# A change to a kernel

A Trainium2 kernel in Tile for eight cores. Each change is traced through the code before it is run; then its result is given, and at the end why.

## The inputs

From the reference program:

~~~python
kernel_name = 'mk_xattn_ffn_d1_seqx_r8_bac557'
~~~

The reference program's inputs, by name, type and shape, before any split over the cores:

~~~text
x: bfloat16 [16, 56, 512]
ctx_4096: bfloat16 [16, 1500, 512]
L0_xattn_Wq: bfloat16 [512, 512]
L0_xattn_bq: bfloat16 [512]
L0_xattn_Wk: bfloat16 [512, 512]
L0_xattn_bk: bfloat16 [512]
L0_ffn_gate_w: bfloat16 [16, 512]
L0_ffn_bias: bfloat16 [16]
L0_ffn_Wg: bfloat16 [16, 256, 512]
L0_ffn_Wu: bfloat16 [16, 256, 512]
L0_ffn_Wd: bfloat16 [16, 512, 256]
L0_ffn_Sg: bfloat16 [256, 512]
L0_ffn_Su: bfloat16 [256, 512]
L0_ffn_Sd: bfloat16 [512, 256]
~~~

## The kernel

This version passes the check below.

~~~python
from concourse import bass, mybir
BF = mybir.dt.bfloat16
F32 = mybir.dt.float32
I32 = mybir.dt.int32
ACTF = mybir.ActivationFunctionType
ALU = mybir.AluOpType
AX = mybir.AxisListType
ENG = mybir.EngineType
GROUP = [list(range(8))]
SHARD = ("core_a", "core_b", "hbm")
T = 56
NT = 12
FULL = 11
REST = 92
EPS = 1e-5
def input_shard_spec():
    return {
        "x": (SHARD, None, None),
        "ctx_4096": (SHARD, None, None),
        "L0_ffn_Wg": (SHARD, None, None),
        "L0_ffn_Wu": (SHARD, None, None),
        "L0_ffn_Wd": (SHARD, None, None),
    }
def kernel(tc, ins, outs):
    nc = tc.nc
    out = outs[0]
    x, ctx = ins["x"], ins["ctx_4096"]
    Wq, bq, Wk = ins["L0_xattn_Wq"], ins["L0_xattn_bq"], ins["L0_xattn_Wk"]
    gw, gb = ins["L0_ffn_gate_w"], ins["L0_ffn_bias"]
    Wg, Wu, Wd = ins["L0_ffn_Wg"], ins["L0_ffn_Wu"], ins["L0_ffn_Wd"]
    Sg, Su, Sd = ins["L0_ffn_Sg"], ins["L0_ffn_Su"], ins["L0_ffn_Sd"]
    with tc.sbuf_pool(name="sb", bufs=1) as sb, tc.sbuf_pool(name="wk", bufs=3) as wk, \
            tc.psum_pool(name="ptr", bufs=4) as ptr, tc.psum_pool(name="ps", bufs=2) as pS, \
            tc.psum_pool(name="pc", bufs=2) as pC:
        def st(shape, dt, name):
            return sb.tile(shape, dt, name=name)
        def bank(pool, name, dt=F32):
            return pool.tile([128, 512 if dt == F32 else 1024], dt, name=name, tag="t")
        xall = [st([128, 8, 4, T], BF, f"xall{b}") for b in range(2)]
        cwall = [st([128, 8, T], BF, f"cwall{b}") for b in range(2)]
        recv0 = st([128, 8, 4, T], BF, "recv0")
        recv1 = [st([128, 8, 2, T], BF, f"recv1{h}") for h in range(2)]
        gat0 = st([T, 8, 512], BF, "gat0")
        gat1 = [st([T, 8, 256], BF, f"gat1{h}") for h in range(2)]
        nc.scalar.preload_act_table_set("natural_log_exp_and_others")
        epst = st([128, 1], F32, "epst")
        onesb = st([128, 128], BF, "onesb")
        meanb = st([128, 128], BF, "meanb")
        ident = st([128, 128], BF, "ident")
        hot = st([128, 16, 128], BF, "hot")
        diag = [st([128, T], BF, f"diag{b}") for b in range(2)]
        scx = [st([T, 20], F32, f"scx{b}") for b in range(2)]
        nc.vector.memset(onesb[:], 1.0)
        nc.vector.memset(epst[:], EPS)
        nc.gpsimd.affine_select(out=ident[:], in_=onesb[:], pattern=[[-1, 128]], compare_op=ALU.is_equal, fill=0.0, base=0, channel_multiplier=1)
        nc.vector.memset(meanb[:], 1.0 / 512)
        nc.gpsimd.memset(hot[:], 1.0)
        for b in range(2):
            nc.vector.memset(diag[b][:], 0.0)
            nc.vector.memset(cwall[b][:], 0.0)
            nc.vector.memset(scx[b][:], 1e30)
        nc.gpsimd.affine_select(out=hot[:], in_=hot[:], pattern=[[-1, 16], [0, 128]], compare_op=ALU.is_equal, fill=0.0, base=0, channel_multiplier=1)
        sel = st([128, 2, 128], BF, "sel")
        pid = nc.gpsimd.partition_id()
        nc.gpsimd.tensor_copy(sel[:], hot[:, bass.ds(pid * 2, 2), :])
        xs = st([112, 512], BF, "xs")
        nc.sync.dma_start(out=xs[:], in_=x[:, :, :].rearrange("b t d -> (b t) d"))
        wq = st([128, 4, 512], BF, "wq")
        nc.sync.dma_start(out=wq[:], in_=Wq[:, :].rearrange("(k p) d -> p k d", p=128))
        wkk = st([128, 4, 512], BF, "wkk")
        nc.sync.dma_start(out=wkk[:], in_=Wk[:, :].rearrange("(k p) d -> p k d", p=128))
        cx = []
        for b in range(2):
            c = st([128, NT, 512], BF, f"cx{b}")
            main = ctx[b, 0:FULL * 128, :].rearrange("(p i) d -> p i d", i=FULL)
            r0 = FULL * 128
            for lo, hi in ((0, 3), (3, 5), (5, 7), (7, 9), (9, 11)):
                nc.sync.dma_start(out=c[:, lo + 1:hi + 1, :], in_=main[:, lo:hi, :])
                if lo == 0:
                    nc.sync.dma_start(out=c[0:80, 0, :], in_=ctx[b, r0:r0 + 80, :])
                    nc.sync.dma_start(out=c[80:92, 0, :], in_=ctx[b, r0 + 80:r0 + 92, :])
            cx.append(c)
        bqT = st([128, 4], BF, "bqT")
        nc.scalar.dma_start(out=bqT[:], in_=bq[:].rearrange("(k p) -> p k", p=128))
        gws = st([16, 512], BF, "gws")
        nc.scalar.dma_start(out=gws[:], in_=gw[:, :])
        gbb = st([T, 16], BF, "gbb")
        nc.scalar.dma_start(out=gbb[:], in_=gb[:].rearrange("(o e) -> o e", o=1).to_broadcast((T, 16)))
        wraw = {}
        for e in range(2):
            for nm, w in (("g", Wg), ("u", Wu)):
                t = st([128, 2, 512], BF, f"w{nm}{e}")
                nc.sync.dma_start(out=t[:], in_=w[e].rearrange("(i p) h -> p i h", p=128))
                wraw[nm, e] = t
        for e in range(2):
            t = st([128, 4, 256], BF, f"wd{e}")
            nc.sync.dma_start(out=t[:], in_=Wd[e].rearrange("(k p) i -> p k i", p=128))
            wraw["d", e] = t
        for nm, w in (("g", Sg), ("u", Su)):
            t = st([128, 2, 512], BF, f"s{nm}")
            nc.sync.dma_start(out=t[:], in_=w[:, :].rearrange("(i p) h -> p i h", p=128))
            wraw[nm, 2] = t
        t = st([128, 4, 256], BF, "sd")
        nc.sync.dma_start(out=t[:], in_=Sd[:, :].rearrange("(k p) i -> p k i", p=128))
        wraw["d", 2] = t
        flip = [0]
        def evac(dst, src, on=None):
            flip[0] ^= 1
            if on == "v" or on is None and flip[0]:
                nc.vector.tensor_copy(dst, src)
            else:
                nc.scalar.copy(dst, src)
        def transposes(dst, srcs, rows=128, on=None):
            ps = bank(ptr, "tr", BF)
            v = ps[:, 0:len(srcs) * rows].rearrange("p (n r) -> p n r", r=rows)
            for i, s in enumerate(srcs):
                nc.tensor.transpose(v[:, i, :], s, ident[0:rows, 0:rows])
            evac(dst, v, on)
        with tc.collective(replica_groups=GROUP, sems=10, shared_outs=[
                xall[0][:], xall[1][:], cwall[0][0:16], cwall[1][0:16], recv0[:], recv1[0][:], recv1[1][:], gat0[:], gat1[0][:], gat1[1][:]]) as cc, \
                tc.manual_schedule(engines={ENG.PE, ENG.Activation, ENG.DVE}):
            sems = list(cc.sems)
            bs = st([112, 6], F32, "bs1")
            mv = st([112, 2], F32, "mv1")
            nc.vector.bn_stats(bs[:], xs[:])
            nc.vector.bn_aggr(mv[:], bs[:])
            rs = st([112, 1], F32, "rs1")
            nc.scalar.activation(rs[:], mv[:, 1:2], ACTF.Ln, bias=epst[0:112])
            nc.scalar.activation(rs[:], rs[:], ACTF.Exp, scale=-0.5)
            xn = st([112, 512], BF, "xn1")
            nc.vector.tensor_scalar(xn[:], xs[:], mv[:, 0:1], rs[:], ALU.subtract, ALU.mult)
            scr = bank(pC, "scr")
            def warm(n):
                for _ in range(n):
                    nc.tensor.matmul(scr[:], onesb[:], onesb[:].unsqueeze(1).to_broadcast((128, 4, 128)), start=True, stop=True)
            warm(5)
            warm(4)
            xnT = st([128, 4, 112], BF, "xnT1")
            transposes(xnT[:], [xn[:, k * 128:(k + 1) * 128] for k in range(4)], 112, "v")
            wqT = st([128, 4, 512], BF, "wqT")
            for d in range(4):
                transposes(wqT[:, :, d * 128:(d + 1) * 128], [wq[:, d, k * 128:(k + 1) * 128] for k in range(4)], on="vs"[d % 2])
            cT = [st([128, NT, 4, 128], BF, f"cT{b}") for b in range(2)]
            rows = [REST] + [128] * FULL
            def ctx_tile(b, j, on):
                r = rows[j]
                ps = bank(ptr, "tr", BF)
                v = ps[:, 0:512].rearrange("p (k r) -> p k r", k=4)
                for k in range(4):
                    nc.tensor.transpose(v[:, k, 0:r], cx[b][0:r, j, k * 128:(k + 1) * 128], ident[0:r, 0:r])
                evac(cT[b][:, j, :, 0:r], v[:, :, 0:r], on)
            def project(dst, w, src, scale=None):
                for h in range(2):
                    P = bank(pC, "pq")
                    for d in (2 * h, 2 * h + 1):
                        o = P[:, (d % 2) * 112:(d % 2 + 1) * 112]
                        for k in range(4):
                            nc.tensor.matmul(o, w[:, k, d * 128:(d + 1) * 128], src[:, k, :], start=(k == 0), stop=(k == 3))
                    v = P[:, 0:224].rearrange("p (k t) -> p k t", k=2)
                    o = dst[:, 2 * h:2 * h + 2]
                    if scale is None:
                        nc.vector.tensor_tensor(o, v, bqT[:, 2 * h:2 * h + 2].unsqueeze(2).to_broadcast((128, 2, 112)), ALU.add)
                    elif h == 0:
                        nc.vector.tensor_scalar(o, v, scale, None, ALU.mult)
                    else:
                        nc.scalar.activation(o, v, ACTF.Copy, scale=scale)
            qT = st([128, 4, 112], BF, "qT")
            project(qT, wqT, xnT)
            ctx_tile(0, 1, "v")
            ctx_tile(0, 2, "s")
            ctx_tile(0, 3, "v")
            q2 = st([128, 4, 112], BF, "q2")
            project(q2, wkk, qT, 512.0 ** -0.5)
            S = {}
            pm = [[st([128, T], BF, f"pm{b}{h}") for h in range(2)] for b in range(2)]
            def score(b, *js):
                for j in js:
                    h = j // 6
                    first = j in (1, 6)
                    if first:
                        S[b, h] = bank(pS, f"S{b}{h}")
                    o = (j % 6) * T
                    for k in range(4):
                        nc.tensor.matmul(S[b, h][0:rows[j], o:o + T], cT[b][:, j, k, 0:rows[j]], q2[:, k, b * T:(b + 1) * T],
                                         start=(first and k == 0), stop=False, skip_group_check=True)
            def tile_max(b, h, lo, hi, dst):
                nc.vector.tensor_reduce(dst[:], S[b, h][:, lo * T:hi * T].rearrange("p (i t) -> p t i", t=T), AX.X, ALU.max)
            def max_first(b):
                tile_max(b, 0, 1, 6, pm[b][0])
                nc.vector.tensor_tensor(pm[b][0][0:REST], pm[b][0][0:REST], S[b, 0][0:REST, 0:T], ALU.max)
            def max_rest(b):
                tile_max(b, 1, 0, 6, pm[b][1])
                nc.vector.tensor_tensor(pm[b][0][:], pm[b][0][:], pm[b][1][:], ALU.max)
            def max_second(b):
                tile_max(b, 1, 0, 4, pm[b][1])
                nc.vector.tensor_tensor(pm[b][0][:], pm[b][0][:], pm[b][1][:], ALU.max)
            def max_third(b):
                tile_max(b, 1, 4, 6, pm[b][1])
                nc.vector.tensor_tensor(pm[b][0][:], pm[b][0][:], pm[b][1][:], ALU.max)
            def row_max(b):
                pt = bank(pC, "pt", BF)
                nc.tensor.transpose(pt[0:T, 0:128], pm[b][0][:], ident[:])
                mx = st([T, 1], F32, f"mx{b}")
                nc.vector.tensor_reduce(mx[:], pt[0:T, 0:128], AX.X, ALU.max)
                nc.vector.tensor_scalar(diag[b][0:T, :], ident[0:T, 0:T], mx[:], -1.0, ALU.mult, ALU.mult)
            at = [st([128, NT, T], BF, f"at{b}") for b in range(2)]
            def exps(b):
                d = diag[b][:].unsqueeze(1)
                S0, S1 = S[b, 0], S[b, 1]
                nc.tensor.matmul(S0[:, T:6 * T], onesb[:], d.to_broadcast((128, 5, T)), start=False, stop=False, skip_group_check=True)
                nc.tensor.matmul(S0[0:REST, 0:T], onesb[:, 0:REST], diag[b][:], start=False, stop=True, skip_group_check=True)
                nc.tensor.matmul(S1[:, 0:6 * T], onesb[:], d.to_broadcast((128, 6, T)), start=False, stop=True, skip_group_check=True)
                nc.scalar.activation(at[b][:, 1:6, :], S0[:, T:6 * T].rearrange("p (i t) -> p i t", t=T), ACTF.Exp)
                nc.scalar.activation(at[b][0:REST, 0, :], S0[0:REST, 0:T], ACTF.Exp)
                return nc.scalar.activation(at[b][:, 6:12, :], S1[:, 0:6 * T].rearrange("p (i t) -> p i t", t=T), ACTF.Exp)
            A = {}
            order = (1, 2, 3, 4, 5, 0, 6, 7, 8, 9, 10, 11)
            x2T = [st([128, 4, T], F32, f"x2T{b}") for b in range(2)]
            xc = [st([128, 4, T], F32, f"xc{b}") for b in range(2)]
            xn2 = [st([128, 4, T], BF, f"xn2{b}") for b in range(2)]
            xlo = [st([128, 4, T], BF, f"xlo{b}") for b in range(2)]
            sq = [st([128, 4, T], BF, f"sq{b}") for b in range(2)]
            rc = [st([128, T], F32, f"rc{b}") for b in range(2)]
            rstd = {}
            def row_sums(b):
                A[b, 0], A[b, 1] = bank(pC, f"A0{b}"), bank(pC, f"A1{b}")
                for j in order:
                    nc.tensor.matmul(A[b, 1][:, 2 * T:3 * T], onesb[0:rows[j], :], at[b][0:rows[j], j, :], start=(j == 1), stop=(j == 11), skip_group_check=True)
            def attend(b, h):
                for dk in range(2):
                    for j in order:
                        c0 = (2 * h + dk) * 128
                        nc.tensor.matmul(A[b, h][:, dk * T:(dk + 1) * T], cx[b][0:rows[j], j, c0:c0 + 128], at[b][0:rows[j], j, :],
                                         start=(dk == 0 and j == 1), stop=(dk == 1 and j == 11), skip_group_check=True)
            def recip(b):
                nc.vector.reciprocal(rc[b][:], A[b, 1][:, 2 * T:3 * T])
            tmp = [st([128, 4, T], F32, f"tmp{b}") for b in range(2)]
            x2b = [st([128, 4, T], BF, f"x2b{b}") for b in range(2)]
            def residual(b, h):
                t = tmp[b][:, 2 * h:2 * h + 2]
                xv = xT[:, 2 * h:2 * h + 2, b * T:(b + 1) * T]
                nc.vector.tensor_tensor(t, A[b, h][:, 0:2 * T].rearrange("p (k t) -> p k t", k=2), rc[b][:].unsqueeze(1).to_broadcast((128, 2, T)), ALU.mult)
                nc.gpsimd.tensor_tensor(x2T[b][:, 2 * h:2 * h + 2], t, xv, ALU.add)
                nc.vector.tensor_tensor(x2b[b][:, 2 * h:2 * h + 2], t, xv, ALU.add)
            def mean_mm(b):
                M = A[b, "m"] = bank(pC, f"M{b}")
                for k in range(4):
                    nc.tensor.matmul(M[:, 0:T], meanb[:], x2b[b][:, k, :], start=(k == 0), stop=(k == 3))
            def center(b):
                for h in range(2):
                    o = xc[b][:, 2 * h:2 * h + 2]
                    nc.vector.tensor_tensor(o, x2T[b][:, 2 * h:2 * h + 2], A[b, "m"][:, 0:T].unsqueeze(1).to_broadcast((128, 2, T)), ALU.subtract)
                    nc.scalar.activation(sq[b][:, 2 * h:2 * h + 2], o, ACTF.Square)
            def var_mm(b):
                V = A[b, "v"] = bank(pC, f"V{b}")
                for k in range(4):
                    nc.tensor.matmul(V[:, 0:T], meanb[:], sq[b][:, k, :], start=(k == 0), stop=(k == 3))
            def rstd_act(b):
                r = st([128, T], F32, f"r{b}")
                nc.scalar.activation(r[:], A[b, "v"][:, 0:T], ACTF.Ln, bias=epst[:])
                nc.scalar.activation(r[:], r[:], ACTF.Exp, scale=-0.5)
                rstd[b] = r[:].unsqueeze(1).to_broadcast((128, 4, T))
            def rstd_newton(b):
                v = st([128, T], F32, f"v{b}")
                nc.vector.tensor_scalar(v[:], A[b, "v"][:, 0:T], EPS, None, ALU.add)
                y = st([128, T], I32, f"y{b}")
                h = st([128, T], F32, f"h{b}")
                nc.vector.tensor_scalar(y[:], v[:].bitcast(I32), -0.5, float(0x5F3759DF), ALU.mult, ALU.add)
                yf = y[:].bitcast(F32)
                rstd[b] = yf.unsqueeze(1).to_broadcast((128, 4, T))
                def step():
                    nc.vector.tensor_tensor(h[:], yf, yf, ALU.mult)
                    nc.vector.scalar_tensor_tensor(h[:], h[:], -0.5, v[:], ALU.mult, ALU.mult)
                    nc.vector.scalar_tensor_tensor(yf, h[:], 1.5, yf, ALU.add, ALU.mult)
                return step
            def normed(b):
                nc.vector.tensor_tensor(xn2[b][:], xc[b][:], rstd[b], ALU.mult)
                n = cc.remote_dma_broadcast_einops(xall[b][:], xn2[b][:], remote_sem=sems[b], repeat="R p k t -> S p R k t")
                cc.wait_inc(sems[b], n, acquire=[xall[b][:]])
                nc.gpsimd.tensor_tensor(xc[b][:], xc[b][:], rstd[b], ALU.mult)
                nc.gpsimd.tensor_tensor(xlo[b][:], xc[b][:], xn2[b][:], ALU.subtract)
            gwT = st([128, 4, 16], BF, "gwT")
            lgs = {}
            def gate_mm(b):
                lg = lgs[b] = bank(pC, f"lg{b}")
                for h, src in enumerate((xn2[b], xlo[b])):
                    for k in range(4):
                        nc.tensor.matmul(lg[0:T, 0:16], src[:, k, :], gwT[:, k, :], start=(h == 0 and k == 0), stop=(h == 1 and k == 3))
            def gate(b):
                lg = lgs[b]
                th = st([T, 16], F32, f"th{b}")
                sc = scx[b]
                nc.scalar.activation(th[:], lg[0:T, 0:16], ACTF.Tanh, scale=0.5)
                nc.vector.tensor_scalar(th[:], th[:], 0.5, 0.5, ALU.mult, ALU.add)
                nc.vector.tensor_tensor(sc[:, 0:16], th[:], gbb[:], ALU.add)
                m8 = st([T, 8], F32, f"m8{b}")
                nc.vector.max(m8[:], sc[:, 0:16])
                nc.vector.memset(m8[:, 4:8], 1e30)
                rep = st([T, 20], F32, f"rep{b}")
                nc.vector.match_replace(rep[:], m8[:], sc[:], 0.0)
                w = st([T, 16], F32, f"w{b}")
                ws = st([T, 1], F32, f"ws{b}")
                nc.vector.scalar_tensor_tensor(w[:], sc[:, 0:16], 1.0, rep[:, 0:16], ALU.mult, ALU.subtract, accum_out=ws[:])
                nc.vector.tensor_scalar(ws[:], ws[:], 1e-20, None, ALU.add)
                nc.vector.reciprocal(ws[:], ws[:])
                cw = st([T, 16], BF, f"cw{b}")
                nc.vector.tensor_scalar(cw[:], w[:], ws[:], None, ALU.mult)
                return cw
            def send_cw(b, cw):
                ps = bank(pS, "cwt", BF)
                nc.tensor.transpose(ps[0:16, 0:T], cw[:], ident[0:T, 0:T])
                cwT = st([16, T], BF, f"cwT{b}")
                nc.vector.tensor_copy(cwT[:], ps[0:16, 0:T])
                n = cc.remote_dma_broadcast_einops(cwall[b][0:16], cwT[:], remote_sem=sems[2 + b], repeat="R p t -> S p R t")
                cc.wait_inc(sems[2 + b], n, acquire=[cwall[b][0:16]])
            wT = {}
            todo = []
            for e in range(3):
                for nm in ("g", "u"):
                    wT[nm, e] = st([128, 4, 256], BF, f"w{nm}T{e}")
                wT["d", e] = st([128, 2, 512], BF, f"wdT{e}")
            def w_in(on, nm, e, i):
                transposes(wT[nm, e][:, :, i * 128:(i + 1) * 128], [wraw[nm, e][:, i, k * 128:(k + 1) * 128] for k in range(4)], on=on)
            def w_out(on, e, i):
                transposes(wT["d", e][:, i, :].rearrange("p (k r) -> p k r", k=4), [wraw["d", e][:, k, i * 128:(i + 1) * 128] for k in range(4)], on=on)
            for e in range(2):
                for nm in ("g", "u"):
                    for i in range(2):
                        todo.append((w_in, (nm, e, i)))
            for e in range(2):
                for i in range(2):
                    todo.append((w_out, (e, i)))
            for nm in ("g", "u"):
                for i in range(2):
                    todo.append((w_in, (nm, 2, i)))
            for i in range(2):
                todo.append((w_out, (2, i)))
            def fill(n, on):
                for c in range(n):
                    f, a = todo.pop(0)
                    f(on[c % len(on)], *a)
            cwB = {}
            def spread_cw(b):
                for e in range(2):
                    P = bank(pS, "cwp")
                    nc.tensor.matmul(P[:, 0:448], sel[:, e, :], cwall[b][:].rearrange("p r t -> p (r t)"), start=True, stop=True)
                    t = wk.tile([128, 448], BF, name="cwB", tag=f"cwB{e}")
                    nc.scalar.activation(t[:], P[:, 0:448], ACTF.Copy, scale=0.5)
                    cwB[b, e] = t
            z = [st([128, 4, 448], BF, f"z{b}") for b in range(2)]
            pend = {}
            def up_mm(nm, b, e, i):
                P = bank(ptr, nm.upper())
                for k in range(4):
                    nc.tensor.matmul(P[:, 0:448], wT[nm, e][:, k, i * 128:(i + 1) * 128], xall[b][:, :, k, :], start=(k == 0), stop=(k == 3))
                return P
            def unit_g(b, e, i):
                G = up_mm("g", b, e, i)
                s = wk.tile([128, 448], F32, name="s", tag="s")
                nc.scalar.activation(s[:], G[:, 0:448], ACTF.Tanh, scale=0.5)
                pend[b, e, i] = [G, None, s]
            def unit_u(b, e, i):
                pend[b, e, i][1] = up_mm("u", b, e, i)
            def unit_mm(b, e, i):
                unit_g(b, e, i)
                unit_u(b, e, i)
            def unit_gu(b, e, i):
                G, U, s = pend[b, e, i]
                t = wk.tile([128, 448], BF, name="t", tag="tt", bufs=4)
                a = wk.tile([128, 448], BF, name="a", tag="ta", bufs=2)
                nc.vector.scalar_tensor_tensor(a[:], s[:], 1.0, G[:, 0:448], ALU.add, ALU.mult)
                nc.vector.tensor_tensor(t[:], U[:, 0:448], a[:], ALU.mult)
                pend[b, e, i] = t
            def unit_cw(b, e, i):
                nc.vector.tensor_tensor(z[b][:, e * 2 + i, :], pend[b, e, i][:], cwB[b, e][:], ALU.mult)
            def down(b, k, dst):
                D = bank(pS, "D")
                for j in range(4):
                    nc.tensor.matmul(D[:, 0:448], wT["d", j // 2][:, j % 2, k * 128:(k + 1) * 128], z[b][:, j, :], start=(j == 0), stop=(j == 3))
                evac(dst, D[:, 0:448].rearrange("p (r t) -> p r t", t=T))
            zs = [st([128, 2, T], BF, f"zs{b}") for b in range(2)]
            def shared(b):
                P = bank(pC, "sh")
                for j, nm in enumerate(("g", "u")):
                    for i in range(2):
                        o = (j * 2 + i) * T
                        for k in range(4):
                            nc.tensor.matmul(P[:, o:o + T], wT[nm, 2][:, k, i * 128:(i + 1) * 128], xn2[b][:, k, :], start=(j == 0 and i == 0 and k == 0), stop=(j == 1 and i == 1 and k == 3), skip_group_check=True)
                s = st([128, 2 * T], F32, f"shs{b}")
                a = st([128, 2 * T], F32, f"sha{b}")
                nc.scalar.activation(s[:], P[:, 0:2 * T], ACTF.Tanh, scale=0.5)
                nc.vector.scalar_tensor_tensor(a[:], s[:], 1.0, P[:, 0:2 * T], ALU.add, ALU.mult)
                nc.vector.scalar_tensor_tensor(zs[b][:].rearrange("p i t -> p (i t)"), P[:, 2 * T:4 * T], 0.5, a[:], ALU.mult, ALU.mult)
            fo = [st([T, 512], BF, f"fo{b}") for b in range(2)]
            def finish(b, k0, n, src):
                O = bank(pC, "O")
                for k in range(n):
                    for i in range(2):
                        nc.tensor.matmul(O[:, k * T:(k + 1) * T], wT["d", 2][:, i, (k0 + k) * 128:(k0 + k + 1) * 128], zs[b][:, i, :], start=(k == 0 and i == 0), stop=False, skip_group_check=True)
                for r in range(8):
                    nc.tensor.matmul(O[:, 0:n * T], ident[:], src[:, r].rearrange("p k t -> p (k t)"), start=False, stop=(r == 7), skip_group_check=True)
                f = st([128, n, T], BF, f"f{b}{k0}")
                nc.vector.tensor_tensor(f[:], O[:, 0:n * T].rearrange("p (k t) -> p k t", t=T), x2T[b][:, k0:k0 + n, :], ALU.add)
                return f
            def token_major(b, k0, n, f):
                ps = bank(pC, "ot", BF)
                for k in range(n):
                    nc.tensor.transpose(ps[0:T, k * 128:(k + 1) * 128], f[:, k, :], ident[:])
                nc.vector.tensor_copy(fo[b][:, k0 * 128:(k0 + n) * 128], ps[0:T, 0:n * 128])
            def gather(b, lo, dst, s):
                n = dst.shape[2]
                inc = cc.remote_dma_broadcast_einops(dst[:], fo[b][:, lo:lo + n], remote_sem=s, repeat="R p d -> S p R d")
                cc.wait_inc(s, inc, acquire=[dst[:]])
                nc.sync.dma_start(out=out.rearrange("(r b) t d -> b t r d", b=2)[b][:, :, lo:lo + n], in_=dst[:])
            ctx_tile(0, 0, "v")
            ctx_tile(0, 4, "s")
            ctx_tile(0, 5, "v")
            score(0, 1, 2, 3, 0)
            ctx_tile(0, 6, "s")
            ctx_tile(0, 7, "v")
            score(0, 4, 5)
            ctx_tile(0, 8, "v")
            ctx_tile(0, 9, "s")
            max_first(0)
            score(0, 6, 7)
            ctx_tile(0, 10, "v")
            ctx_tile(0, 11, "s")
            score(0, 8, 9)
            max_second(0)
            score(0, 10, 11)
            max_third(0)
            xT = st([128, 4, 112], BF, "xT")
            transposes(xT[:], [xs[:, k * 128:(k + 1) * 128] for k in range(4)], 112, "s")
            ctx_tile(1, 1, "s")
            row_max(0)
            ctx_tile(1, 2, "s")
            exps(0)
            ctx_tile(1, 3, "v")
            ctx_tile(1, 0, "v")
            row_sums(0)
            attend(0, 0)
            recip(0)
            ctx_tile(1, 4, "s")
            attend(0, 1)
            residual(0, 0)
            residual(0, 1)
            ctx_tile(1, 5, "s")
            score(1, 1, 2, 3, 0)
            mean_mm(0)
            center(0)
            ctx_tile(1, 6, "s")
            ctx_tile(1, 7, "v")
            score(1, 4, 5)
            var_mm(0)
            rstd_act(0)
            ctx_tile(1, 8, "v")
            nc.scalar.preload_act_table_set("exp_and_others")
            transposes(gwT[:], [gws[:, k * 128:(k + 1) * 128] for k in range(4)], 16, "s")
            normed(0)
            ctx_tile(1, 9, "v")
            score(1, 6, 7)
            ctx_tile(1, 10, "v")
            ctx_tile(1, 11, "v")
            score(1, 8, 9)
            fill(2, "s")
            score(1, 10, 11)
            max_first(1)
            max_rest(1)
            fill(2, "s")
            gate_mm(0)
            row_max(1)
            fill(4, "s")
            exps(1)
            cw = gate(0)
            unit_g(0, 0, 0)
            row_sums(1)
            attend(1, 0)
            recip(1)
            send_cw(0, cw)
            residual(1, 0)
            attend(1, 1)
            residual(1, 1)
            unit_u(0, 0, 0)
            mean_mm(1)
            unit_gu(0, 0, 0)
            center(1)
            unit_g(0, 0, 1)
            var_mm(1)
            step = rstd_newton(1)
            unit_u(0, 0, 1)
            step()
            spread_cw(0)
            unit_gu(0, 0, 1)
            step()
            unit_cw(0, 0, 0)
            unit_mm(0, 1, 0)
            step()
            unit_cw(0, 0, 1)
            normed(1)
            unit_gu(0, 1, 0)
            fill(4, "s")
            unit_mm(0, 1, 1)
            unit_cw(0, 1, 0)
            unit_gu(0, 1, 1)
            gate_mm(1)
            cw = gate(1)
            unit_cw(0, 1, 1)
            part0 = st([128, 4, 8, T], BF, "part0")
            fill(6, "s")
            for k in range(4):
                down(0, k, part0[:, k])
                if k == 1:
                    send_cw(1, cw)
            n = cc.remote_dma_broadcast_einops(recv0[:], part0[:], remote_sem=sems[4], rearrange="R p k S t -> S p R k t")
            cc.wait_inc(sems[4], n, acquire=[recv0[:]])
            shared(0)
            for e in range(2):
                for i in range(2):
                    unit_mm(1, e, i)
                    unit_gu(1, e, i)
                    if (e, i) == (0, 0):
                        spread_cw(1)
                    unit_cw(1, e, i)
                    if (e, i) == (1, 0):
                        f = finish(0, 0, 4, recv0)
            token_major(0, 0, 4, f)
            gather(0, 0, gat0, sems[7])
            part1 = [st([128, 2, 8, T], BF, f"part1{h}") for h in range(2)]
            for h in range(2):
                for k in range(2):
                    down(1, 2 * h + k, part1[h][:, k])
                n = cc.remote_dma_broadcast_einops(recv1[h][:], part1[h][:], remote_sem=sems[5 + h], rearrange="R p k S t -> S p R k t")
                cc.wait_inc(sems[5 + h], n, acquire=[recv1[h][:]])
            shared(1)
            for h in range(2):
                f = finish(1, 2 * h, 2, recv1[h])
                token_major(1, 2 * h, 2, f)
                gather(1, h * 256, gat1[h], sems[8 + h])
~~~

## The check

Each version is built for the chip and then run in the instruction-level simulator with its race detector on. The run must end, and the outputs must be finite and agree with the reference within bounds. A version can fail by a data race, a semaphore race, a deadlock, NaN or inf, wrong values, a read of memory that it has not written, or a refusal by the build. The simulator fills memory that was never written with NaN and refuses most reads of bytes that still belong to an earlier tile. Tile gives a tile its slot at its first write; tiles of one tag take their slots in the order in which the code first writes them, while other ready work may be reordered; a deadlock over slots is found when the kernel is built.

## Change 1, to the kernel above

~~~diff
--- before.py
+++ after.py
@@ -13,6 +13,7 @@
 FULL = 11
 REST = 92
 EPS = 1e-5
+SPLIT = (40, 16)
 def input_shard_spec():
     return {
         "x": (SHARD, None, None),
@@ -39,9 +40,9 @@
         xall = [st([128, 8, 4, T], BF, f"xall{b}") for b in range(2)]
         cwall = [st([128, 8, T], BF, f"cwall{b}") for b in range(2)]
         recv0 = st([128, 8, 4, T], BF, "recv0")
-        recv1 = [st([128, 8, 2, T], BF, f"recv1{h}") for h in range(2)]
+        recv1 = [st([128, 8, 4, n], BF, f"recv1{h}") for h, n in enumerate(SPLIT)]
         gat0 = st([T, 8, 512], BF, "gat0")
-        gat1 = [st([T, 8, 256], BF, f"gat1{h}") for h in range(2)]
+        gat1 = [st([n, 8, 512], BF, f"gat1{h}") for h, n in enumerate(SPLIT)]
         nc.scalar.preload_act_table_set("natural_log_exp_and_others")
         epst = st([128, 1], F32, "epst")
         onesb = st([128, 128], BF, "onesb")
@@ -282,15 +283,15 @@
             gwT = st([128, 4, 16], BF, "gwT")
             lgs = {}
             def gate_mm(b):
-                lg = lgs[b] = bank(pC, f"lg{b}")
+                lg = bank(pC, f"lg{b}")
                 for h, src in enumerate((xn2[b], xlo[b])):
                     for k in range(4):
                         nc.tensor.matmul(lg[0:T, 0:16], src[:, k, :], gwT[:, k, :], start=(h == 0 and k == 0), stop=(h == 1 and k == 3))
+                th = lgs[b] = st([T, 16], F32, f"th{b}")
+                nc.scalar.activation(th[:], lg[0:T, 0:16], ACTF.Tanh, scale=0.5)
             def gate(b):
-                lg = lgs[b]
-                th = st([T, 16], F32, f"th{b}")
+                th = lgs[b]
                 sc = scx[b]
-                nc.scalar.activation(th[:], lg[0:T, 0:16], ACTF.Tanh, scale=0.5)
                 nc.vector.tensor_scalar(th[:], th[:], 0.5, 0.5, ALU.mult, ALU.add)
                 nc.vector.tensor_tensor(sc[:, 0:16], th[:], gbb[:], ALU.add)
                 m8 = st([T, 8], F32, f"m8{b}")
@@ -364,20 +365,26 @@
             def unit_mm(b, e, i):
                 unit_g(b, e, i)
                 unit_u(b, e, i)
-            def unit_gu(b, e, i):
+            def unit_a(b, e, i):
                 G, U, s = pend[b, e, i]
-                t = wk.tile([128, 448], BF, name="t", tag="tt", bufs=4)
                 a = wk.tile([128, 448], BF, name="a", tag="ta", bufs=2)
                 nc.vector.scalar_tensor_tensor(a[:], s[:], 1.0, G[:, 0:448], ALU.add, ALU.mult)
+                pend[b, e, i][2] = a
+            def unit_t(b, e, i):
+                G, U, a = pend[b, e, i]
+                t = wk.tile([128, 448], BF, name="t", tag="tt", bufs=4)
                 nc.vector.tensor_tensor(t[:], U[:, 0:448], a[:], ALU.mult)
                 pend[b, e, i] = t
+            def unit_gu(b, e, i):
+                unit_a(b, e, i)
+                unit_t(b, e, i)
             def unit_cw(b, e, i):
                 nc.vector.tensor_tensor(z[b][:, e * 2 + i, :], pend[b, e, i][:], cwB[b, e][:], ALU.mult)
-            def down(b, k, dst):
-                D = bank(pS, "D")
+            def down(b, k, dst, on):
+                D = bank(ptr, "D")
                 for j in range(4):
                     nc.tensor.matmul(D[:, 0:448], wT["d", j // 2][:, j % 2, k * 128:(k + 1) * 128], z[b][:, j, :], start=(j == 0), stop=(j == 3))
-                evac(dst, D[:, 0:448].rearrange("p (r t) -> p r t", t=T))
+                evac(dst, D[:, 0:448].rearrange("p (r t) -> p r t", t=T), on)
             zs = [st([128, 2, T], BF, f"zs{b}") for b in range(2)]
             def shared(b):
                 P = bank(pC, "sh")
@@ -391,27 +398,28 @@
                 nc.scalar.activation(s[:], P[:, 0:2 * T], ACTF.Tanh, scale=0.5)
                 nc.vector.scalar_tensor_tensor(a[:], s[:], 1.0, P[:, 0:2 * T], ALU.add, ALU.mult)
                 nc.vector.scalar_tensor_tensor(zs[b][:].rearrange("p i t -> p (i t)"), P[:, 2 * T:4 * T], 0.5, a[:], ALU.mult, ALU.mult)
-            fo = [st([T, 512], BF, f"fo{b}") for b in range(2)]
-            def finish(b, k0, n, src):
+            def finish(b, t0, n, src):
                 O = bank(pC, "O")
-                for k in range(n):
+                for k in range(4):
                     for i in range(2):
-                        nc.tensor.matmul(O[:, k * T:(k + 1) * T], wT["d", 2][:, i, (k0 + k) * 128:(k0 + k + 1) * 128], zs[b][:, i, :], start=(k == 0 and i == 0), stop=False, skip_group_check=True)
+                        nc.tensor.matmul(O[:, k * n:(k + 1) * n], wT["d", 2][:, i, k * 128:(k + 1) * 128], zs[b][:, i, t0:t0 + n], start=(k == 0 and i == 0), stop=False, skip_group_check=True)
                 for r in range(8):
-                    nc.tensor.matmul(O[:, 0:n * T], ident[:], src[:, r].rearrange("p k t -> p (k t)"), start=False, stop=(r == 7), skip_group_check=True)
-                f = st([128, n, T], BF, f"f{b}{k0}")
-                nc.vector.tensor_tensor(f[:], O[:, 0:n * T].rearrange("p (k t) -> p k t", t=T), x2T[b][:, k0:k0 + n, :], ALU.add)
+                    nc.tensor.matmul(O[:, 0:4 * n], ident[:], src[:, r].rearrange("p k t -> p (k t)"), start=False, stop=(r == 7), skip_group_check=True)
+                f = st([128, 4, n], BF, f"f{b}{t0}")
+                nc.vector.tensor_tensor(f[:], O[:, 0:4 * n].rearrange("p (k t) -> p k t", t=n), x2T[b][:, :, t0:t0 + n], ALU.add)
                 return f
-            def token_major(b, k0, n, f):
+            def token_major(b, t0, n, f):
                 ps = bank(pC, "ot", BF)
-                for k in range(n):
-                    nc.tensor.transpose(ps[0:T, k * 128:(k + 1) * 128], f[:, k, :], ident[:])
-                nc.vector.tensor_copy(fo[b][:, k0 * 128:(k0 + n) * 128], ps[0:T, 0:n * 128])
-            def gather(b, lo, dst, s):
-                n = dst.shape[2]
-                inc = cc.remote_dma_broadcast_einops(dst[:], fo[b][:, lo:lo + n], remote_sem=s, repeat="R p d -> S p R d")
+                for k in range(4):
+                    nc.tensor.transpose(ps[0:n, k * 128:(k + 1) * 128], f[:, k, :], ident[:])
+                fo = st([n, 512], BF, f"fo{b}{t0}")
+                nc.vector.tensor_copy(fo[:], ps[0:n, 0:512])
+                return fo
+            def gather(b, t0, fo, dst, s):
+                n = dst.shape[0]
+                inc = cc.remote_dma_broadcast_einops(dst[:], fo[:], remote_sem=s, repeat="R p d -> S p R d")
                 cc.wait_inc(s, inc, acquire=[dst[:]])
-                nc.sync.dma_start(out=out.rearrange("(r b) t d -> b t r d", b=2)[b][:, :, lo:lo + n], in_=dst[:])
+                nc.sync.dma_start(out=out.rearrange("(r b) t d -> b t r d", b=2)[b][t0:t0 + n], in_=dst[:])
             ctx_tile(0, 0, "v")
             ctx_tile(0, 4, "s")
             ctx_tile(0, 5, "v")
@@ -466,73 +474,97 @@
             score(1, 10, 11)
             max_first(1)
             max_rest(1)
-            fill(2, "s")
             gate_mm(0)
+            fill(1, "v")
             row_max(1)
-            fill(4, "s")
+            fill(2, "vs")
             exps(1)
-            cw = gate(0)
+            fill(2, "v")
             unit_g(0, 0, 0)
             row_sums(1)
+            recip(1)
             attend(1, 0)
-            recip(1)
-            send_cw(0, cw)
             residual(1, 0)
             attend(1, 1)
             residual(1, 1)
             unit_u(0, 0, 0)
+            unit_a(0, 0, 0)
             mean_mm(1)
-            unit_gu(0, 0, 0)
             center(1)
             unit_g(0, 0, 1)
+            unit_t(0, 0, 0)
             var_mm(1)
+            cw = gate(0)
             step = rstd_newton(1)
             unit_u(0, 0, 1)
+            unit_a(0, 0, 1)
             step()
+            send_cw(0, cw)
+            unit_t(0, 0, 1)
+            step()
+            fill(1, "s")
+            unit_g(0, 1, 0)
+            step()
+            normed(1)
+            unit_a(0, 1, 0)
+            unit_u(0, 1, 0)
+            unit_t(0, 1, 0)
             spread_cw(0)
-            unit_gu(0, 0, 1)
-            step()
             unit_cw(0, 0, 0)
-            unit_mm(0, 1, 0)
-            step()
             unit_cw(0, 0, 1)
-            normed(1)
-            unit_gu(0, 1, 0)
-            fill(4, "s")
-            unit_mm(0, 1, 1)
+            unit_g(0, 1, 1)
+            fill(2, "s")
             unit_cw(0, 1, 0)
-            unit_gu(0, 1, 1)
+            unit_a(0, 1, 1)
+            unit_u(0, 1, 1)
+            unit_t(0, 1, 1)
+            unit_cw(0, 1, 1)
+            fill(2, "s")
             gate_mm(1)
             cw = gate(1)
-            unit_cw(0, 1, 1)
             part0 = st([128, 4, 8, T], BF, "part0")
-            fill(6, "s")
             for k in range(4):
-                down(0, k, part0[:, k])
-                if k == 1:
-                    send_cw(1, cw)
+                fill(1, "s")
+                down(0, k, part0[:, k], "vs"[k % 2])
             n = cc.remote_dma_broadcast_einops(recv0[:], part0[:], remote_sem=sems[4], rearrange="R p k S t -> S p R k t")
             cc.wait_inc(sems[4], n, acquire=[recv0[:]])
+            fill(2, "s")
+            send_cw(1, cw)
+            unit_mm(1, 0, 0)
+            unit_gu(1, 0, 0)
             shared(0)
-            for e in range(2):
-                for i in range(2):
-                    unit_mm(1, e, i)
-                    unit_gu(1, e, i)
-                    if (e, i) == (0, 0):
-                        spread_cw(1)
-                    unit_cw(1, e, i)
-                    if (e, i) == (1, 0):
-                        f = finish(0, 0, 4, recv0)
-            token_major(0, 0, 4, f)
-            gather(0, 0, gat0, sems[7])
-            part1 = [st([128, 2, 8, T], BF, f"part1{h}") for h in range(2)]
-            for h in range(2):
-                for k in range(2):
-                    down(1, 2 * h + k, part1[h][:, k])
-                n = cc.remote_dma_broadcast_einops(recv1[h][:], part1[h][:], remote_sem=sems[5 + h], rearrange="R p k S t -> S p R k t")
+            unit_mm(1, 0, 1)
+            spread_cw(1)
+            unit_cw(1, 0, 0)
+            unit_gu(1, 0, 1)
+            unit_cw(1, 0, 1)
+            f = finish(0, 0, T, recv0)
+            unit_mm(1, 1, 0)
+            unit_gu(1, 1, 0)
+            unit_cw(1, 1, 0)
+            fo = token_major(0, 0, T, f)
+            gather(0, 0, fo, gat0, sems[7])
+            unit_mm(1, 1, 1)
+            unit_gu(1, 1, 1)
+            unit_cw(1, 1, 1)
+            t0 = 0
+            zv = z[1][:].rearrange("p j (r t) -> p j r t", t=T)
+            for h, m in enumerate(SPLIT):
+                part = st([128, 4, 8, m], BF, f"part1{h}")
+                per = 1 if 16 * m > 512 else 2
+                for k0 in range(0, 4, per):
+                    D = bank(ptr, "D")
+                    for k in range(k0, k0 + per):
+                        for j in range(4):
+                            nc.tensor.matmul(D[:, (k - k0) * 8 * m:(k - k0 + 1) * 8 * m], wT["d", j // 2][:, j % 2, k * 128:(k + 1) * 128], zv[:, j, :, t0:t0 + m], start=(j == 0), stop=(j == 3))
+                    evac(part[:, k0:k0 + per], D[:, 0:per * 8 * m].rearrange("p (k r t) -> p k r t", r=8, t=m), "vs"[(k0 // per) % 2])
+                n = cc.remote_dma_broadcast_einops(recv1[h][:], part[:], remote_sem=sems[5 + h], rearrange="R p k S t -> S p R k t")
                 cc.wait_inc(sems[5 + h], n, acquire=[recv1[h][:]])
+                t0 += m
             shared(1)
-            for h in range(2):
-                f = finish(1, 2 * h, 2, recv1[h])
-                token_major(1, 2 * h, 2, f)
-                gather(1, h * 256, gat1[h], sems[8 + h])
+            t0 = 0
+            for h, m in enumerate(SPLIT):
+                f = finish(1, t0, m, recv1[h])
+                fo = token_major(1, t0, m, f)
+                gather(1, t0, fo, gat1[h], sems[8 + h])
+                t0 += m
~~~

### Trace

**Step 1. The diff in order.**
- `SPLIT = (40, 16)`; `recv1` becomes [128,8,4,40] and [128,8,4,16]; `gat1` becomes [40,8,512] and [16,8,512].
- `gate_mm` gains the Tanh that reads `lg` (pC) and stores `th` in `lgs`; `gate` starts from `th`.
- `unit_gu` is cut into `unit_a` (reads G) and `unit_t` (reads U); tags `ta`, `tt`.
- `down` moves from pS to ptr and takes an engine.
- `finish`, `token_major`, `gather` split by token instead of by feature block; `fo` is now per call.
- The schedule from `gate_mm(0)` on is reordered: fills, `recip(1)`, gates, `send_cw`, units, the down projection of batch 1.

**Step 2. Does every weight transpose still precede its reader?** `todo` holds 8 + 4 + 4 + 2 = 18 entries. The calls give 2 (the kept one), 1, 2, 2, 1, 2, 2, four of 1, then 2: 18, so no pop from an empty list.
- Before `unit_g(0, 0, 0)`: 7 done, that is g0, u0, g1 and the first half of u1.
- `fill(1, "s")` makes 8, so `unit_u(0, 1, 0)` and `unit_u(0, 1, 1)` have u1.
- 12 are done before the first `down`, covering d0 and d1.
- 16 after the loop gives g2 and u2; 18 gives d2, before `shared(0)` and `finish`.

No read goes ahead of its write.

**Step 3. Does ptr (4 slots) deadlock?** PE order: five `tr`, G00, U00, G01, U01, `tr`, G10, U10, G11, two `tr`, U11, two `tr`, then (`tr`, D) four times. At U01, the only earlier live ones can be G01 plus U00; G00 is read by `unit_a(0,0,0)` and U00 by `unit_t(0,0,0)`, both earlier on DVE. The `tr` after U01 has at most G01 and U01 live. G11 can meet G10 and U10; their readers `unit_a(0,1,0)`, `unit_t(0,1,0)` precede the `unit_cw` calls that wait for `spread_cw(0)`. The two fills after G11 are evacuated on ACT behind G11's Tanh, which needs only G11. Each release depends on earlier work.

For batch 1, `unit_mm(1, 0, 1)` makes G,U of (1,0,0) plus two more, four at most, and `unit_gu(1, 0, 0)` is already ahead. D tiles are evacuated on DVE or ACT after matmuls already issued. No cycle.

**Step 4. pC (2 slots).** First-write order: lg0, pt, A11, A01, M1, V1, lg1, sh, O, ot, sh, O, ot, O, ot. A11 comes before A01 because `row_sums` writes `A[b, 1]`. The lg0 reader is now the Tanh directly behind `gate_mm(0)` on ACT, so lg0 frees earlier than `gate(0)`. M1 needs a slot of A01 or A11: `residual(1, 0)` reads A01 before it. V1 needs the other: `residual(1, 1)` is before `center(1)`. lg1 needs M1, read in `center`. Closed.

**Step 5. Is `recip(1)` sound right after `row_sums(1)`?** Row sums fill columns 112 to 167 of A11 with stop at j = 11. `recip` reads them. `attend(1, 1)` later starts in the same bank with `start=True`; the Trainium skill's PSUM page says this clears bits and not data, and the read is already ordered ahead by Tile's bank dependency. `rc[1]` exists before `residual(1, 0)`.

**Step 6. The unit pieces.** `pend` is `[G, None, s]`. For (0,1,0), `unit_a` runs first and sets entry 2, `unit_u` then sets entry 1, and `unit_t` reads both. For (0,0,0), `unit_u` precedes `unit_a`. Each `a` is consumed before the next `unit_a`, so two `ta` slots suffice. Live `tt`: t00, t01, t10 before `unit_cw(0, 0, 0)`, then t11 after `unit_cw(0, 1, 0)`; three at most of four. `s` has three slots and each is freed by its `unit_a`.

**Step 7. The gates.** `cw = gate(0)` now sits after `var_mm(1)`, and `send_cw(0, cw)` follows before `cw = gate(1)` rebinds the name. `th` is written by ACT under `th{b}` before DVE rewrites it. `preload_act_table_set("exp_and_others")` precedes, and the ScalarE page lists tanh in that set.

**Step 8. Could cores wait on each other?** `spread_cw(0)` waits for all cores' `cwall[0]`; `send_cw(0)` stands before it with nothing remote between except `normed(1)`'s send. `send_cw(1)` now follows the `sems[4]` wait. Even if that wait blocks its issuer, every core has sent `recv0` before it. `spread_cw(1)` follows `send_cw(1)`. Each semaphore of the ten still serves one transfer: 0–3, 4, 5–6, 7, 8–9.

**Step 9. The batch 1 down projection by hand.** h = 0, m = 40: 16·40 = 640 > 512, so per = 1; D uses 320 columns, within a bank; four trips, evacuated v, s, v, s. h = 1, m = 16: 256, so per = 2; k0 = 0 and 2; columns 0–127 and 128–255. Does the second k's `start` ruin the first? Its group is already finished and only bits are cleared, so data stays. The moving operand `zv[:, j, :, t0:t0 + m]` is [128,8,m] with row step 56, end 40 + 16 = 56, inside the row. The evacuation shape [128,per,8,m] matches `part[:, k0:k0 + per]`. `part` [128,4,8,m] to `recv1[h]` [128,8,4,m] follows `R p k S t -> S p R k t`, the form `part0` uses with T.

**Step 10. `finish` and the outputs.** For n = 40, O has 160 columns; for 16, 64; for 56, 224. The first matmul starts, other column blocks meet clear bits and overwrite, and all eight identity matmuls add over the contiguous `src[:, r]` of 4n. The layout (k t) agrees on both operands, and `x2T[b][:, :, t0:t0 + n]` matches. Transposing `f[:, k, :]` [128,n] gives [n,128] from partition 0. `fo` [n,512] goes to `gat1` [n,8,512]; the output slice `[t0:t0 + n]` is [n,8,512]. Rows 0–39 and 40–55 cover all 56. Names `f00`, `f10`, `f140`, `fo00`, `fo10`, `fo140` are distinct.

**Step 11. Space.** `gat1` grows by 8 KiB, `fo` by 1 KiB; `recv1` and `part1` keep 3584 bytes each. The printed tiles, wk included, come to roughly 203,000 of about 212,800 bytes per partition. The gap is nearly 10 KiB; any hidden reservation by the collective is not printed.

**Step 12. pS.** After `exps(1)` it serves only `cwt` and `cwp`, each evacuated at once. Both `S[1, h]` are read in `exps(1)` before `cwt`. No hold remains.

**Step 13. Weighing.** No fault was found. The riskiest new access is the strided 40/16-token read of `z[1]` into shared D banks; `t0 += m` and the `per` rule keep it in bounds. The residual risk is space and slot order. The forecast is a pass.

Verdict before the run: it passes the check (chance of passing: 87 in 100).

### Result

The version passed the check.

## Why change 1 passed

A near version deadlocked:

~~~text
concourse.bass_interp.DeadlockException: Deadlock detected!
Tile A01_766 (needed by I-781, InstMatmult from kernel.py::234) is waiting for a slot of tag 't' of pool 'pc' (bufs=2); all of that tag's slots are held by A11_767, lg0_709.
If the tiles on a line above must be live at the same time, raise bufs= for their tag or give some of them another tag.
Core 0, ins I-782, InstMatmult from kernel.py::234 deadlocked waiting for instruction I-781, InstMatmult from kernel.py::234 to start in instruction I-782
Core 0, ins I-783, InstMatmult from kernel.py::234 deadlocked waiting for instruction I-782, InstMatmult from kernel.py::234 to start in instruction I-783
[cut]
~~~

From that version to this one:

~~~diff
--- before.py
+++ after.py
@@ -284,13 +284,13 @@
             lgs = {}
             def gate_mm(b):
-                lg = lgs[b] = bank(pC, f"lg{b}")
+                lg = bank(pC, f"lg{b}")
                 for h, src in enumerate((xn2[b], xlo[b])):
                     for k in range(4):
                         nc.tensor.matmul(lg[0:T, 0:16], src[:, k, :], gwT[:, k, :], start=(h == 0 and k == 0), stop=(h == 1 and k == 3))
+                th = lgs[b] = st([T, 16], F32, f"th{b}")
+                nc.scalar.activation(th[:], lg[0:T, 0:16], ACTF.Tanh, scale=0.5)
             def gate(b):
-                lg = lgs[b]
-                th = st([T, 16], F32, f"th{b}")
+                th = lgs[b]
                 sc = scx[b]
-                nc.scalar.activation(th[:], lg[0:T, 0:16], ACTF.Tanh, scale=0.5)
                 nc.vector.tensor_scalar(th[:], th[:], 0.5, 0.5, ALU.mult, ALU.add)
                 nc.vector.tensor_tensor(sc[:, 0:16], th[:], gbb[:], ALU.add)
~~~

The place most likely to break is pool `pc`, whose tag `t` has two slots. From `gate_mm(0)` on, its tiles are first written in the order lg0, pt, A11, A01, M1, V1. pt is freed by `row_max(1)`, so A11 can take that slot; A01, first written in `attend(1, 0)`, then needs lg0's.

The schedule moves `cw = gate(0)` behind `var_mm(1)`. In the near version the only read of lg0, the Tanh, stood inside `gate`, so under the manual ACT order it came after the Square calls of `center(1)`. Those need M1, hence `residual(1, 0)`, hence A01. The cycle closes, and the message names it: "Tile A01_766 ... is waiting for a slot"; all slots "held by A11_767, lg0_709".

Here `nc.scalar.activation(th[:], lg[0:T, 0:16], ACTF.Tanh, scale=0.5)` is the last line of `gate_mm`, ahead on ACT of everything that needs A01. lg0 is released, while `gate` reads `th` in SBUF in place of lg0 and may run late. The starting kernel kept the Tanh in `gate`, but called `gate(0)` before `row_sums(1)`.

The deciding rule, a slot returns only after its tile's last reader, comes from the message together with the code's order.

On a chip. No chip run of this version is shown, and a pass in the simulator leaves that open.

The trace in hindsight. The forecast was right. Step 4 decided it: "The `lg0` reader is now the Tanh directly behind `gate_mm(0)` on ACT, so lg0 frees earlier than `gate(0)`". It gives the slot order and names the releases for M1, V1 and lg1.

Step 2: "12 are done before the first `down`" is one short. 2+1+2+2+1+2+2 is 12, and the loop's `fill(1, "s")` runs before `down(0, 0, ...)`, so 13 are done; the total of 18 and the conclusion stand.

Step 8's "Even if that wait blocks its issuer" need not be supposed: `cc.wait_inc` by default only declares a coming count, and holds later accesses to the acquired buffer.

The pass settles the space doubt of step 11, whose hidden collective reservation was left open.

To carry over. When a change moves a PSUM tile's consumer later in a manual engine order, list the pool's tiles in first-write order and check that the tile's last reader does not come behind work that needs its slot.
